# A change to a kernel

A Trainium2 kernel in Tile for eight cores. Each change is traced through the code before it is run; then its result is given, and at the end why.

## The inputs

From the reference program:

~~~python
kernel_name = 'mk_flamingo_gated_d1_seqx_r2_091c78'
~~~

The reference program's inputs, by name, type and shape, before any split over the cores:

~~~text
x: bfloat16 [16, 256, 512]
ctx_1024: bfloat16 [16, 256, 512]
g_xattn: bfloat16 [1]
g_ffn: bfloat16 [1]
L0_xattn_Wq: bfloat16 [512, 512]
L0_xattn_Wk: bfloat16 [512, 512]
L0_xattn_Wv: bfloat16 [512, 512]
L0_xattn_Wo: bfloat16 [512, 512]
L0_xattn_bo: bfloat16 [512]
L0_ffn_router_w: bfloat16 [512, 8]
L0_ffn_w_gate: bfloat16 [8, 512, 256]
L0_ffn_w_up: bfloat16 [8, 512, 256]
L0_ffn_w_down: bfloat16 [8, 256, 512]
L0_ffn_ws_gate: bfloat16 [512, 512]
L0_ffn_ws_up: bfloat16 [512, 512]
L0_ffn_ws_down: bfloat16 [512, 512]
~~~

## The kernel

This version passes the check below.

~~~python
from concourse import mybir, bass
from concourse.libnrt import PhysicalAddress, get_dma_mask_from_physical, logical_to_physical_core_id
from concourse.masks import make_identity
BF = mybir.dt.bfloat16
F32 = mybir.dt.float32
AF = mybir.ActivationFunctionType
ALU = mybir.AluOpType
AX = mybir.AxisListType
SCALE = float(1.0 / (32.0 ** 0.5))
NEG = -1.0e30
def input_shard_spec():
    cores = ("core_a", "core_b", "hbm")
    return {"x": (cores, None, None), "ctx_1024": (cores, None, None)}
def kernel(tc, ins, outs):
    nc = tc.nc
    x, ctx, out = ins["x"], ins["ctx_1024"], outs[0]
    from contextlib import ExitStack
    with ExitStack() as st:
        sb = st.enter_context(tc.sbuf_pool(name="sb", bufs=1))
        wk = st.enter_context(tc.sbuf_pool(name="wk", bufs=2))
        ps = st.enter_context(tc.psum_pool(name="ps", bufs=1))
        dr = st.enter_context(tc.tile_pool(name="dr", bufs=1, space=bass.MemoryType.DRAM))
        def bank(dtype=F32, shape=None, tag="m", bufs=2, name="m"):
            return ps.tile(shape or [128, 512], dtype, tag=tag, bufs=bufs, name=name)
        every = []
        PE = mybir.EngineType.PE
        warm = sb.tile([128, 512], BF, name="warm")
        nc.vector.memset(warm[:], 0.0)
        half = sb.tile([128, 4], F32, name="half")
        nc.vector.memset(half[:], -0.5)
        tdum = sb.tile([128, 1], F32, name="tdum")
        nc.scalar.activation(out=tdum[:], in_=half[:, 0:1], func=AF.Exp)
        ident = sb.tile([128, 128], BF, name="ident")
        make_identity(nc, ident[:])
        maskU = sb.tile([128, 2, 128], BF, name="maskU")
        nc.gpsimd.memset(maskU[:], 0.0)
        nc.gpsimd.affine_select(
            out=maskU[:], in_=maskU[:], pattern=[[0, 2], [-1, 128]], compare_op=ALU.is_ge,
            fill=NEG, base=0, channel_multiplier=1,
        )
        xs = sb.tile([128, 4, 512], BF, name="xs")
        cT = [sb.tile([128, 4, 256], BF, name=f"cT{b}") for b in range(2)]
        xv = x.rearrange("b (t p) d -> p (b t) d", p=128)
        wkq = sb.tile([128, 8, 512], BF, name="wkq", tag="big0")
        wvo = sb.tile([128, 8, 512], BF, name="wvo", tag="big1")
        wT = {"k": wkq[:, 0:4, :], "q": wkq[:, 4:8, :], "v": wvo[:, 0:4, :], "o": wvo[:, 4:8, :]}
        wraw = {"q": sb.tile([128, 2, 512], BF, name="wraw")[:]}
        gx = sb.tile([128, 2], BF, name="gx")
        bo = sb.tile([128, 512], BF, name="bo")
        rw = sb.tile([128, 4, 8], BF, name="rw")
        wsg = sb.tile([128, 4, 512], BF, name="wsg")
        wsu = sb.tile([128, 4, 512], BF, name="wsu")
        wsd = sb.tile([128, 4, 512], BF, name="wsd")
        cflat = ctx.rearrange("b t d -> (b t) d")
        qv = ins["L0_xattn_Wq"].rearrange("(a p) d -> p a d", p=128)
        nc.sync.dma_start(out=xs[:, 0, :], in_=xv[:, 0, :])
        nc.scalar.dma_start(out=xs[:, 1, :], in_=xv[:, 1, :])
        nc.sync.dma_start_transpose(out=wT["k"][:, :, 0:256], in_=ins["L0_xattn_Wk"][0:256, :])
        nc.scalar.dma_start(out=wraw["q"], in_=qv[:, 0:2, :])
        nc.sync.dma_start_transpose(out=cT[0][:], in_=cflat[0:256, :])
        nc.sync.dma_start_transpose(out=wT["k"][:, :, 256:512], in_=ins["L0_xattn_Wk"][256:512, :])
        nc.scalar.dma_start(out=xs[:, 2:4, :], in_=xv[:, 2:4, :])
        nc.sync.dma_start_transpose(out=wT["v"], in_=ins["L0_xattn_Wv"][:, :])
        nc.sync.dma_start_transpose(out=wT["q"][:, :, 256:512], in_=ins["L0_xattn_Wq"][256:512, :])
        nc.sync.dma_start_transpose(out=cT[1][:], in_=cflat[256:512, :])
        nc.sync.dma_start_transpose(out=wT["o"], in_=ins["L0_xattn_Wo"][:, :])
        nc.gpsimd.dma_start(out=gx[:, 0:1], in_=ins["g_xattn"].rearrange("(a o) -> a o", a=1).broadcast_to([128, 1]))
        nc.gpsimd.dma_start(out=gx[:, 1:2], in_=ins["g_ffn"].rearrange("(a o) -> a o", a=1).broadcast_to([128, 1]))
        nc.gpsimd.dma_start(out=rw[:], in_=ins["L0_ffn_router_w"].rearrange("(a p) e -> p a e", p=128))
        nc.gpsimd.dma_start(out=bo[:], in_=ins["L0_xattn_bo"].rearrange("(a o) -> a o", a=1).broadcast_to([128, 512]))
        wg, wu, wd = [], [], []
        for e in range(8):
            g = sb.tile([128, 4, 256], BF, name=f"wg{e}")
            u = sb.tile([128, 4, 256], BF, name=f"wu{e}")
            wg.append(g)
            wu.append(u)
        def load_gu():
            nc.sync.dma_start(out=wsg[:], in_=ins["L0_ffn_ws_gate"].rearrange("(a p) f -> p a f", p=128))
            yield 1
            nc.sync.dma_start(out=wsu[:], in_=ins["L0_ffn_ws_up"].rearrange("(a p) f -> p a f", p=128))
            yield 1
            for e in range(8):
                nc.sync.dma_start(out=wg[e][:], in_=ins["L0_ffn_w_gate"][e].rearrange("(a p) f -> p a f", p=128))
                yield 1
                nc.sync.dma_start(out=wu[e][:], in_=ins["L0_ffn_w_up"][e].rearrange("(a p) f -> p a f", p=128))
                yield 1
        gu_loads = load_gu()
        for e in range(0, 8, 2):
            wd.append(sb.tile([128, 2, 2, 512], BF, name=f"wd{e}"))
        def load_down():
            nc.gpsimd.dma_start(out=wsd[:], in_=ins["L0_ffn_ws_down"].rearrange("(a p) f -> p a f", p=128))
            for e2 in range(4):
                nc.gpsimd.dma_start(
                    out=wd[e2][:], in_=ins["L0_ffn_w_down"][2 * e2 : 2 * e2 + 2].rearrange("e (a p) d -> p e a d", p=128)
                )
        def evac(out_ap, in_ap, eng):
            if eng == "a":
                nc.scalar.copy(out=out_ap, in_=in_ap)
            else:
                nc.vector.tensor_copy(out=out_ap, in_=in_ap)
        def ln_stats(src, name):
            mv = sb.tile([128, 2], F32, name=f"mv{name}")
            bs = wk.tile([128, 6], F32, name="bs")
            nc.vector.bn_stats(out=bs[:], in_=src)
            nc.vector.bn_aggr(out=mv[:], in_=bs[:])
            rs = sb.tile([128, 1], F32, name=f"rs{name}")
            nc.vector.tensor_scalar(out=rs[:], in0=mv[:, 1:2], scalar1=1e-5, scalar2=None, op0=ALU.add)
            nc.gpsimd.tensor_tensor(out=rs[:], in0=rs[:], in1=half[:, 0:1], op=ALU.pow)
            return mv, rs
        def ln_stats2(srcs, name):
            mv = [sb.tile([128, 2], F32, name=f"mv{name}{t}") for t in range(2)]
            rs = [sb.tile([128, 1], F32, name=f"rs{name}{t}") for t in range(2)]
            bs = [wk.tile([128, 6], F32, name="bs") for t in range(2)]
            def first(t):
                nc.vector.bn_stats(out=bs[t][:], in_=srcs[t])
            def aggr(t):
                nc.vector.bn_aggr(out=mv[t][:], in_=bs[t][:])
            def last(t):
                nc.vector.tensor_scalar(out=rs[t][:], in0=mv[t][:, 1:2], scalar1=1e-5, scalar2=None, op0=ALU.add)
                nc.gpsimd.tensor_tensor(out=rs[t][:], in0=rs[t][:], in1=half[:, 0:1], op=ALU.pow)
            return first, aggr, last, list(zip(mv, rs))
        def ln_norm(src, st_, dst):
            mv, rs = st_
            nc.vector.tensor_scalar(
                out=dst, in0=src, scalar1=mv[:, 0:1], scalar2=rs[:, 0:1], op0=ALU.subtract, op1=ALU.mult
            )
        def transpose_tok(src, dst, eng, tags="mm", qs=(0, 1)):
            for q in qs:
                pt = bank(BF, [128, 2, 256], tag=tags[q])
                for k2 in range(2):
                    kd = 2 * q + k2
                    for t in range(2):
                        nc.tensor.transpose(
                            pt[:, k2, t * 128 : (t + 1) * 128], src[:, t, kd * 128 : (kd + 1) * 128], ident[:]
                        )
                evac(dst[q][:], pt[:], eng[q])
        def flip_dma(src, dst):
            for t in range(2):
                nc.sync.dma_start_transpose(out=dst[:, :, t * 128 : (t + 1) * 128], in_=src[:, t, :])
        def transpose_w(n, half_, tag, eng):
            pt = bank(BF, [128, 4, 256], tag=tag)
            for kd in range(4):
                for o in range(2):
                    nc.tensor.transpose(
                        pt[:, kd, o * 128 : (o + 1) * 128], wraw[n][:, 2 * half_ + o, kd * 128 : (kd + 1) * 128], ident[:]
                    )
            dst = wT[n][:, :, half_ * 256 : (half_ + 1) * 256]
            if eng == "b":
                evac(dst[:, 0:2, :], pt[:, 0:2, :], "v")
                evac(dst[:, 2:4, :], pt[:, 2:4, :], "a")
            else:
                evac(dst, pt[:], eng)
            yield 530
        xT = [[sb.tile([128, 2, 256], BF, name=f"xT0_{q}") for q in range(2)], sb.tile([128, 4, 256], BF, name="xT1")]
        heads = {}
        vA = [sb.tile([128, 2, 16, 33], BF, name=f"vA{b}") for b in range(2)]
        xn = sb.tile([128, 4, 512], BF, name="xn", tag="cw1")
        for b in range(2):
            nc.gpsimd.memset(vA[b][:, :, :, 32:33], 1.0)
        def proj_T(n, b, hp, eng, tag="m", split=False):
            n_og = 1 if split else 2
            for g0 in range(2 * hp, 2 * hp + 2, n_og):
                p = bank(F32, [128, n_og, 256], tag=tag)
                dst = sb.tile([128, n_og, 256], BF, name=f"{n}T{b}_{g0}")
                for o2 in range(n_og):
                    og = g0 + o2
                    for kd in range(4):
                        nc.tensor.matmul(
                            p[:, o2, :], lhsT=wT[n][:, kd, og * 128 : (og + 1) * 128],
                            rhs=cT[b][:, kd, :] if n == "k" else half_of(xT[b], kd),
                            start=(kd == 0), stop=(kd == 3),
                        )
                    heads[n, b, og] = dst[:, o2, :]
                    if o2 < n_og - 1:
                        yield 525
                if n == "k":
                    evac(dst[:], p[:], eng)
                elif eng == "a":
                    nc.scalar.mul(out=dst[:], in_=p[:], mul=SCALE)
                else:
                    nc.vector.tensor_scalar(out=dst[:], in0=p[:], scalar1=SCALE, scalar2=None, op0=ALU.mult)
                yield 525
        def proj_v(b, t, eng, tag="m", h0=0, nh=16):
            p = bank(F32, [128, nh * 32], tag=tag)
            for kd in range(4):
                nc.tensor.matmul(
                    p[:], lhsT=cT[b][:, kd, t * 128 : (t + 1) * 128], rhs=wT["v"][:, kd, h0 * 32 : (h0 + nh) * 32],
                    start=(kd == 0), stop=(kd == 3),
                )
                if kd == 1:
                    yield 33 * nh
            evac(vA[b][:, t, h0 : h0 + nh, 0:32], p[:].rearrange("p (h d) -> p h d", h=nh), eng)
            yield 33 * nh
        def half_of(tiles, kd):
            return tiles[kd // 2][:, kd % 2, :] if isinstance(tiles, list) else tiles[:, kd, :]
        def run(g):
            for _ in g:
                pass
        ysb = [sb.tile([128, 2, 512], BF, name=f"ysb{b}") for b in range(2)]
        COLS = (slice(0, 128), slice(128, 384))
        def att_S(u):
            att_S1(u)
            att_max(u, 0)
            att_max(u, 1)
            att_exp(u)
        def att_S1(u):
            b, og, hf = u["id"]
            rs = (2 * hf, 2 * hf + 1)
            S = ps.tile([128, 2, 512], F32, tag="s", bufs=2, name="s")
            for i, r in enumerate(rs):
                nc.tensor.matmul(
                    S[:, i, :].rearrange("p (a k) -> p a k", a=4)[:, 0:3:2, :], lhsT=ident[:], rhs=maskU[:],
                    start=True, stop=False, skip_group_check=True,
                )
            for i, r in enumerate(rs):
                sl = slice(32 * r, 32 * r + 32)
                nc.tensor.matmul(
                    S[:, i, 0:128], lhsT=heads["q", b, og][sl, 0:128], rhs=heads["k", b, og][sl, 0:128],
                    start=False, stop=True, tile_position=(32 * r, 0), skip_group_check=True,
                )
            for i, r in enumerate(rs):
                sl = slice(32 * r, 32 * r + 32)
                nc.tensor.matmul(
                    S[:, i, 128:384], lhsT=heads["q", b, og][sl, 128:256], rhs=heads["k", b, og][sl, 0:256],
                    start=False, stop=True, tile_position=(32 * r, 0), skip_group_check=True,
                )
            u["S"] = S
            u["E"] = wk.tile([128, 2, 384], BF, name="E_", bufs=4)
        def att_max(u, t):
            u["m", t] = wk.tile([128, 2], F32, name=f"m{t}", bufs=3)
            nc.vector.tensor_reduce(
                out=u["m", t][:], in_=u["S"][:, :, COLS[t]], axis=AX.X, op=ALU.max, negate=True
            )
        def att_exp(u):
            for t in range(2):
                for i in range(2):
                    nc.scalar.activation(
                        out=u["E"][:, i, COLS[t]], in_=u["S"][:, i, COLS[t]], func=AF.Exp, bias=u["m", t][:, i : i + 1]
                    )
        def att_T(u, eng):
            u["P"] = wk.tile([128, 2, 384], BF, name="P", bufs=4)
            if eng == "dma":
                nc.sync.dma_start_transpose(
                    out=u["P"][:].rearrange("p h (c q) -> p (h c) q", c=3), in_=u["E"][:].rearrange("p h k -> p (h k)")
                )
                return
            pp = bank(BF, [128, 2, 384], tag="a")
            for i in range(2):
                for k3 in range(3):
                    nc.tensor.transpose(pp[:, i, k3 * 128 : (k3 + 1) * 128], u["E"][:, i, k3 * 128 : (k3 + 1) * 128], ident[:])
            evac(u["P"][:], pp[:], eng)
        def att_V(u, tag="a"):
            b, og, hf = u["id"]
            P = u["P"]
            Y = bank(F32, [128, 2, 2, 33], tag=tag)
            for i in range(2):
                h = og * 4 + 2 * hf + i
                nc.tensor.matmul(Y[:, 0, i, :], lhsT=P[:, i, 0:128], rhs=vA[b][:, 0, h, :], start=True, stop=True)
                nc.tensor.matmul(Y[:, 1, i, :], lhsT=P[:, i, 128:256], rhs=vA[b][:, 0, h, :], start=True, stop=False)
                nc.tensor.matmul(Y[:, 1, i, :], lhsT=P[:, i, 256:384], rhs=vA[b][:, 1, h, :], start=False, stop=True)
            rc = wk.tile([128, 2, 2, 1], F32, name="rc", bufs=3)
            nc.vector.reciprocal(out=rc[:], in_=Y[:, :, :, 32:33])
            nc.vector.tensor_tensor(
                out=ysb[b][:, :, (og * 4 + 2 * hf) * 32 : (og * 4 + 2 * hf + 2) * 32].rearrange("p a (h d) -> p a h d", h=2),
                in0=Y[:, :, :, 0:32], in1=rc[:].broadcast_to([128, 2, 2, 32]), op=ALU.mult,
            )
        tg = sb.tile([128, 2], F32, name="tg")
        xb = sb.tile([128, 4, 512], F32, name="xb", tag="big2")
        tgbo = sb.tile([128, 512], F32, name="tgbo")
        yT = [[sb.tile([128, 2, 256], BF, name=f"yT0_{q}") for q in range(2)], sb.tile([128, 4, 256], BF, name="yT1")]
        x2 = [sb.tile([128, 2, 512], F32, name=f"x2_{b}") for b in range(2)]
        x2n = [sb.tile([128, 2, 512], BF, name=f"x2n{b}") for b in range(2)]
        x2T = [[sb.tile([128, 2, 256], BF, name=f"x2T0_{q}") for q in range(2)], sb.tile([128, 4, 256], BF, name="x2T1")]
        wbc = [None, None]
        def post_steps(b):
            keep = {}
            def flip(src, dst, qs=(0, 1)):
                if b == 0:
                    transpose_tok(src, dst, "vv" if dst is yT[b] else "va", qs=qs)
                else:
                    flip_dma(src, dst)
            def s0(qs=(0, 1)):
                flip(ysb[b], yT[b], qs)
            def s1(t):
                p = bank(tag="ma"[b or t])
                for kd in range(4):
                    nc.tensor.matmul(
                        p[:], lhsT=half_of(yT[b], kd)[:, t * 128 : (t + 1) * 128], rhs=wT["o"][:, kd, :],
                        start=(kd == 0), stop=(kd == 3),
                    )
                nc.vector.scalar_tensor_tensor(
                    out=x2[b][:, t, :], in0=p[:], scalar=tg[:, 0:1], in1=xb[:, 2 * b + t, :], op0=ALU.mult, op1=ALU.add
                )
                if t == 0:
                    keep["f"] = ln_stats2([x2[b][:, k, :] for k in range(2)], f"f{b}")
                first, aggr, last, st_ = keep["f"]
                if t == 0:
                    first(0)
                else:
                    aggr(0)
                    first(1)
                    last(0)
                    aggr(1)
                    last(1)
                    keep[0], keep[1] = st_
            def s1b(ts_=(0, 1)):
                for t in ts_:
                    ln_norm(x2[b][:, t, :], keep[t], x2n[b][:, t, :])
            def s2():
                flip(x2n[b], x2T[b])
            wts = sb.tile([128, 2, 8], BF, name=f"wts{b}")
            def s3():
                lp = bank(F32, [128, 2, 8], tag="a")
                for t in range(2):
                    for kd in range(4):
                        nc.tensor.matmul(
                            lp[:, t, :], lhsT=half_of(x2T[b], kd)[:, t * 128 : (t + 1) * 128], rhs=rw[:, kd, :],
                            start=(kd == 0), stop=(kd == 3),
                        )
                lg = sb.tile([128, 2, 8], F32, name=f"lg{b}")
                nc.vector.tensor_copy(out=lg[:], in_=lp[:])
                srt = sb.tile([128, 2, 8], F32, name=f"srt{b}")
                ew = sb.tile([128, 2, 8], F32, name=f"ew{b}")
                sm = sb.tile([128, 2], F32, name=f"sm{b}")
                for t in range(2):
                    nc.vector.max(out=srt[:, t, :], in_=lg[:, t, :])
                nm = sb.tile([128, 2], F32, name=f"nm{b}")
                nc.vector.tensor_scalar(out=nm[:], in0=srt[:, :, 0], scalar1=-1.0, scalar2=None, op0=ALU.mult)
                for t in range(2):
                    nc.scalar.activation(
                        out=ew[:, t, :], in_=lg[:, t, :], func=AF.Exp, bias=nm[:, t : t + 1], accum_out=sm[:, t : t + 1]
                    )
                keep.update(lg=lg, srt=srt, ew=ew, sm=sm)
            def s3b():
                lg, srt, ew, sm = keep["lg"], keep["srt"], keep["ew"], keep["sm"]
                rsm = sb.tile([128, 2], F32, name=f"rsm{b}")
                nc.vector.reciprocal(out=rsm[:], in_=sm[:])
                for t in range(2):
                    nc.vector.scalar_tensor_tensor(
                        out=ew[:, t, :], in0=lg[:, t, :], scalar=srt[:, t, 5:6], in1=ew[:, t, :], op0=ALU.is_ge, op1=ALU.mult
                    )
                    nc.vector.tensor_scalar(
                        out=wts[:, t, :], in0=ew[:, t, :], scalar1=rsm[:, t : t + 1], scalar2=None, op0=ALU.mult
                    )
                wbc[b] = sb.tile([128, 8, 256], BF, name=f"wbc{b}", tag=f"cw{b}")
            def s4():
                pt = bank(BF, [8, 2, 128], tag="a")
                for t in range(2):
                    nc.tensor.transpose(pt[:, t, :], wts[:, t, :], ident[:])
                wT8 = sb.tile([8, 256], BF, name=f"wT8{b}")
                nc.vector.tensor_copy(out=wT8[:], in_=pt[:].rearrange("e t p -> e (t p)"))
                wd8 = dr.tile([8, 256], BF, name=f"wd8{b}")
                nc.sync.dma_start(out=wd8[:], in_=wT8[:])
                nc.sync.dma_start(
                    out=wbc[b][:].rearrange("p e t -> p (e t)"),
                    in_=wd8[:].rearrange("(o e) t -> o (e t)", o=1).broadcast_to([128, 2048]),
                )
            return s0, s1, s1b, s2, s3, s3b, s4
        hs = [sb.tile([128, 20, 256], BF, name=f"hs{b}", tag=f"big{3 + b}") for b in range(2)]
        def glu(b, k, tanh, own, pool_scale):
            wg_, wu_, f0, dst, e = (wsg, wsu, 256 * k, 2 * k, None) if k < 2 else (wg[k - 2], wu[k - 2], 0, 2 * k, k - 2)
            if own:
                g = bank(F32, [128, 2, 256])[:]
                u = bank(F32, [128, 2, 256])[:]
            else:
                gu = ps.tile([128, 2, 2, 256], F32, tag="s", bufs=2, name="s")
                g, u = gu[:, 0], gu[:, 1]
            def mm(w_, o, ft):
                fs = slice(f0 + ft * 128, f0 + (ft + 1) * 128)
                for kd in range(4):
                    nc.tensor.matmul(o[:, ft, :], lhsT=w_[:, kd, fs], rhs=half_of(x2T[b], kd), start=(kd == 0), stop=(kd == 3))
            s = wk.tile([128, 2, 256], BF, name="s_act", bufs=3)
            def act():
                if tanh:
                    th = wk.tile([128, 2, 256], F32, name="th", bufs=2)
                    nc.scalar.activation(out=th[:], in_=g, func=AF.Tanh, scale=0.5)
                    return th
                nc.scalar.activation(out=s[:], in_=g, func=AF.Silu)
            mm(wg_, g, 0)
            yield 525
            mm(wg_, g, 1)
            if own:
                th = act()
            yield 525
            mm(wu_, u, 0)
            yield 525
            mm(wu_, u, 1)
            if not own:
                th = act()
            if tanh:
                nc.vector.scalar_tensor_tensor(out=s[:], in0=th[:], scalar=1.0, in1=g, op0=ALU.add, op1=ALU.mult)
            sc = 0.5
            h = hs[b][:, dst : dst + 2, :] if e is None else wk.tile([128, 2, 256], BF, name="h", bufs=5)[:]
            if tanh:
                nc.vector.scalar_tensor_tensor(out=h, in0=u, scalar=sc, in1=s[:], op0=ALU.mult, op1=ALU.mult)
            else:
                nc.vector.tensor_tensor(out=h, in0=u, in1=s[:], op=ALU.mult)
            if e is not None:
                for ft in range(2):
                    (nc.gpsimd if pool_scale else nc.vector).tensor_tensor(
                        out=hs[b][:, dst + ft, :], in0=h[:, ft, :], in1=wbc[b][:, e, :], op=ALU.mult
                    )
            yield 525
        oc = [sb.tile([128, 512 if i < 3 else 256], BF, name=f"oc{i}") for i in range(5)]
        every.extend(sb.tile([128, 7, 512], BF, name=f"ev{c}", tag=f"big{c}") for c in range(3))
        PIECES = ((0, 0, 0, 512), (0, 1, 0, 512), (1, 0, 0, 512), (1, 1, 0, 256), (1, 1, 256, 256))
        def down(k):
            b, t, c0, n = PIECES[k]
            p = bank(F32, [128, n])
            ts_ = slice(t * 128, (t + 1) * 128)
            for j in range(20):
                rhs = wsd[:, j, c0 : c0 + n] if j < 4 else wd[(j - 4) // 4][:, (j - 4) // 2 % 2, (j - 4) % 2, c0 : c0 + n]
                nc.tensor.matmul(p[:], lhsT=hs[b][:, j, ts_], rhs=rhs, start=(j == 0), stop=(j == 19))
                if j % 2 == 1 and j < 19:
                    yield n
            nc.vector.scalar_tensor_tensor(
                out=oc[k][:], in0=p[:], scalar=tg[:, 1:2], in1=x2[b][:, t, c0 : c0 + n], op0=ALU.mult, op1=ALU.add
            )
            yield n
        def chain(*gs):
            for g in gs:
                yield from g
        def call(f, *a):
            f(*a)
            yield 500
        def pump(g, ns):
            while ns > 0:
                got = next(g, None)
                if got is None:
                    return
                ns -= got
        ET = mybir.EngineType
        mctx = tc.manual_schedule(engines={ET.PE, ET.DVE, ET.Activation, ET.Pool})
        mctx.__enter__()
        def heat(n):
            wps = bank(tag="a")
            for _ in range(n):
                nc.tensor.matmul(wps[:], lhsT=warm[:, 0:128], rhs=warm[:], start=True, stop=True)
        heat(10)
        ln0 = [ln_stats(xs[:, t, :], f"1_{t}") for t in range(2)]
        run(transpose_w("q", 0, "m", "a"))
        for t in range(2):
            ln_norm(xs[:, t, :], ln0[t], xn[:, t, :])
        transpose_tok(xn[:, 0:2, :], xT[0], "va", "ma")
        heat(2)
        run(proj_T("k", 0, 0, "a", tag="a"))
        run(proj_T("q", 0, 0, "v", split=True))
        units = [{"id": (b, og, hf)} for b in range(2) for og in range(4) for hf in range(2)]
        att_S(units[0])
        att_S(units[1])
        run(proj_T("k", 0, 1, "a"))
        ln1 = [ln_stats(xs[:, t, :], f"1_{t}") for t in (2, 3)]
        mctx.__exit__(None, None, None)
        mctx = tc.manual_schedule(engines={ET.PE, ET.Pool, ET.SP})
        mctx.__enter__()
        nc.scalar.activation(out=tg[:], in_=gx[:], func=AF.Tanh)
        fill = chain(
            proj_v(0, 0, "v"), proj_T("q", 0, 1, "a"), proj_v(0, 1, "v"), proj_T("k", 1, 0, "a"), proj_T("q", 1, 0, "a"),
            proj_T("k", 1, 1, "a"), proj_T("q", 1, 1, "a"), proj_v(1, 0, "a"), proj_v(1, 1, "a"),
        )
        p0 = post_steps(0)
        p1 = post_steps(1)
        moe0 = chain(*[glu(0, k, True, k < 2, True) for k in range(10)])
        BY_PE = (0, 1, 7)
        def t_dma(i):
            att_T(units[i], "dma")
            next(gu_loads, None)
            if i >= 10:
                next(gu_loads, None)
        for i in range(7):
            if i == 0:
                pump(fill, 350)
            if i == 2:
                flip_dma(xn[:, 2:4, :], xT[1])
            att_T(units[i], "va"[i] if i in BY_PE else "dma")
            if i >= 2:
                next(gu_loads, None)
            if i == 1:
                for t in (2, 3):
                    ln_norm(xs[:, t, :], ln1[t - 2], xn[:, t, :])
            att_S(units[i + 2])
            if i == 0:
                pump(fill, 350)
                nc.gpsimd.tensor_scalar(out=tgbo[:], in0=bo[:], scalar1=tg[:, 0:1], scalar2=None, op0=ALU.mult)
                for t in range(4):
                    nc.gpsimd.tensor_tensor(out=xb[:, t, :], in0=xs[:, t, :], in1=tgbo[:], op=ALU.add)
            elif i == 1:
                pump(fill, 2100)
            elif i == 2:
                pump(fill, 1050)
                att_V(units[0])
                att_V(units[1])
            else:
                pump(fill, 350)
                att_V(units[i - 2])
                if i < 6:
                    pump(fill, 350)
        mctx.__exit__(None, None, None)
        mctx = tc.manual_schedule(engines={ET.PE, ET.Pool, ET.SP, ET.DVE})
        mctx.__enter__()
        p0[0]((0,))
        pump(fill, 350)
        att_T(units[7], "a")
        att_S(units[9])
        att_V(units[5])
        att_S1(units[10])
        att_V(units[6])
        att_V(units[7], tag="m")
        att_max(units[10], 0)
        att_max(units[10], 1)
        att_exp(units[10])
        t_dma(8)
        pump(fill, 350)
        p0[0]((1,))
        t_dma(9)
        att_S(units[11])
        p0[1](0)
        p0[1](1)
        t_dma(10)
        p0[2]((0,))
        att_S1(units[12])
        att_max(units[12], 0)
        p0[2]((1,))
        att_max(units[12], 1)
        att_exp(units[12])
        run(fill)
        att_V(units[8])
        t_dma(11)
        att_S1(units[13])
        p0[3]()
        att_max(units[13], 0)
        att_max(units[13], 1)
        att_exp(units[13])
        att_V(units[9])
        mctx.__exit__(None, None, None)
        mctx = tc.manual_schedule(engines={ET.PE, ET.Pool, ET.SP})
        mctx.__enter__()
        for i in range(12, 18):
            if i < 16:
                t_dma(i)
            if i + 2 < 16:
                att_S(units[i + 2])
            pump(moe0, 700)
            att_V(units[i - 2])
            if i < 15:
                p0[i - 8]()
            pump(moe0, 700)
        for _ in gu_loads:
            pass
        p1[0]()
        load_down()
        pump(moe0, 4200)
        p1[1](0)
        p1[1](1)
        rest = chain(moe0, down(0), down(1))
        pump(rest, 5200)
        p1[2]()
        p1[3]()
        pump(rest, 5200)
        p1[4]()
        pump(rest, 1050)
        p1[5]()
        pump(rest, 1050)
        p1[6]()
        run(rest)
        moe1 = chain(*[glu(1, k, False, False, False) for k in range(10)])
        ov = out.rearrange("(r b) (t p) d -> b t p r d", b=2, t=2)
        every.extend(sb.tile([128, 7, 256], BF, name=f"ev{c}") for c in (3, 4))
        with tc.collective(replica_groups=[list(range(8))], shared_outs=[e[:] for e in every], sems=4) as cc:
            def phys(arm, rank):
                first = arm.logical - arm.logical % 8
                return logical_to_physical_core_id(first + rank, arm.node_id_4, trn_type="TRN2")
            def piece(k, r0, r1):
                b, t, c0, n = PIECES[k]
                return ov[b, t][:, r0:r1, c0 : c0 + n]
            def ship(sem, ks):
                for k in ks:
                    nc.scalar.dma_start(out=piece(k, 0, 1), in_=oc[k][:])
                dsts = [every[k][:] for k in ks]
                for arm in tc.SwitchCoreId([ET.Pool, ET.SP], n=256):
                    rank = arm.logical % 8
                    root = phys(arm, 0)
                    if rank == 0:
                        cc.wait_entry_barrier(synchronizes=dsts)
                        total = sum(
                            bin(get_dma_mask_from_physical(phys(arm, r), root)).count("1") for r in range(1, 8)
                        )
                        cc.wait_inc(cc.sems[sem], total * len(ks), acquire=dsts)
                        for k in ks:
                            nc.sync.dma_start(out=piece(k, 1, 8), in_=every[k][:])
                    else:
                        pa = PhysicalAddress.from_phys(root, node_id=arm.node_id_4)
                        for k in ks:
                            cc.remote_dma(
                                every[k][:, rank - 1, :], oc[k][:], remote_sem=cc.sems[sem],
                                pid=pa.pnc, routing_id=pa.rid,
                                dma_engine_mask=get_dma_mask_from_physical(int(arm.pa.phys), root),
                            )
            pump(moe1, 4200)
            ship(0, [0, 1])
            run(moe1)
            run(down(2))
            ship(1, [2])
            run(down(3))
            ship(2, [3])
            run(down(4))
            ship(3, [4])
        mctx.__exit__(None, None, None)
~~~

## The check

Each version is built for the chip and then run in the instruction-level simulator with its race detector on. The run must end, and the outputs must be finite and agree with the reference within bounds. A version can fail by a data race, a semaphore race, a deadlock, NaN or inf, wrong values, a read of memory that it has not written, or a refusal by the build. The simulator fills memory that was never written with NaN and refuses most reads of bytes that still belong to an earlier tile. Tile gives a tile its slot at its first write; tiles of one tag take their slots in the order in which the code first writes them, while other ready work may be reordered; a deadlock over slots is found when the kernel is built. The race detector takes semaphore waits and drains, with what follows from them, as order. Queue order serves between TensorE's matmuls and transposes, except in the row-tile case below; on another engine it does not order a compute instruction's write after an earlier compute instruction's read, whatever the distance. It also counts as data races, when nothing orders them, two engines on one PSUM bank and 32-partition quadrant, reads included; two matmuls from different row tiles of one tiling mode into one bank and quadrant; and two Pool instructions in which different Q7 cores both read or both write the same 16 partitions, the cores being counted from each operand's start partition. A wait on an engine's compute instruction covers its earlier compute instructions. Most reads of SBUF or PSUM bytes last written under another tensor's name are refused, padding included.

## Change 1, to the kernel above

~~~diff
--- before.py
+++ after.py
@@ -456,7 +456,7 @@
         nc.scalar.activation(out=tg[:], in_=gx[:], func=AF.Tanh)
         fill = chain(
             proj_v(0, 0, "v"), proj_T("q", 0, 1, "a"), proj_v(0, 1, "v"), proj_T("k", 1, 0, "a"), proj_T("q", 1, 0, "a"),
-            proj_T("k", 1, 1, "a"), proj_T("q", 1, 1, "a"), proj_v(1, 0, "a"), proj_v(1, 1, "a"),
+            proj_T("k", 1, 1, "a"), proj_v(1, 0, "a"), proj_T("q", 1, 1, "a"), proj_v(1, 1, "a"),
         )
         p0 = post_steps(0)
         p1 = post_steps(1)
@@ -491,9 +491,10 @@
                 att_V(units[0])
                 att_V(units[1])
             else:
-                pump(fill, 350)
+                if i < 6:
+                    pump(fill, 350)
                 att_V(units[i - 2])
-                if i < 6:
+                if i < 5:
                     pump(fill, 350)
         mctx.__exit__(None, None, None)
         mctx = tc.manual_schedule(engines={ET.PE, ET.Pool, ET.SP, ET.DVE})
@@ -517,16 +518,16 @@
         p0[1](0)
         p0[1](1)
         t_dma(10)
+        run(fill)
         p0[2]((0,))
         att_S1(units[12])
         att_max(units[12], 0)
         p0[2]((1,))
         att_max(units[12], 1)
         att_exp(units[12])
-        run(fill)
+        att_S1(units[13])
         att_V(units[8])
         t_dma(11)
-        att_S1(units[13])
         p0[3]()
         att_max(units[13], 0)
         att_max(units[13], 1)
@@ -536,15 +537,17 @@
         mctx = tc.manual_schedule(engines={ET.PE, ET.Pool, ET.SP})
         mctx.__enter__()
         for i in range(12, 18):
+            if i == 12:
+                p0[4]()
+            pump(moe0, 700)
             if i < 16:
                 t_dma(i)
             if i + 2 < 16:
                 att_S(units[i + 2])
             pump(moe0, 700)
             att_V(units[i - 2])
-            if i < 15:
+            if i in (13, 14):
                 p0[i - 8]()
-            pump(moe0, 700)
         for _ in gu_loads:
             pass
         p1[0]()
~~~

### Trace

1. The hunks in order.
- Hunk 1 swaps `proj_v(1, 0, "a")` and `proj_T("q", 1, 1, "a")` in `fill`: tag "m" banks, `vA[1]`, `heads["q",1,2..3]`.
- Hunk 2 removes two `pump(fill, 350)` calls, the first at i = 6 and the trailing one at i = 5.
- Hunk 3 moves `run(fill)` up before `p0[2]((0,))`, and `att_S1(units[13])` up before `att_V(units[8])`: tags "m", "s".
- Hunk 4 moves `p0[4]()` to the top of trip 12, runs both `pump(moe0, 700)` calls before `att_V`, and puts `p0[5]`, `p0[6]` at the end of trips 13 and 14: `wts`, `wbc[0]`, `hs[0]`, tags "a", "s", "m".

2. Hunks 1 and 2, by count. Each `fill` member yields twice, about 525 each, and `pump(fill, 350)` takes one yield. Trip 0 takes 2 (v(0,0)), trip 1 takes 4 (q(0,1), v(0,1)), trip 2 takes 2 (k(1,0)), trip 3 takes 2 (q(1,0)), trip 4 takes 2 (k(1,1)). Trip 5 now takes 1, the first half of v(1,0). Trip 6 takes none. Its `att_S(units[8])` has id (1,0,0) and needs q and k of og 0, finished in trips 2 and 3. Closed.

3. Then `p0[0]((0,))` and `pump(fill, 350)` finish v(1,0); the pump after `t_dma(8)` does the first half of q(1,1). Units 9, 10 and 11 use og 0 and 1 only. Does `att_S1(units[12])`, id (1,2,0), come before q(1,1) is evacuated? `run(fill)` now stands above it and completes q(1,1) and v(1,1). `att_V(units[8])` reads `vA[1]` both t halves, also after `run(fill)`. Closed by the moved line.

4. Can the half-open q(1,1) bank starve tag "m" (2 slots)? While it is open, `p0[0]((1,))` takes the other slot, evacuated by `evac(dst[q][:], pt[:], eng[q])`, and `p0[1](0)` then takes that slot after the release. `run(fill)` finishes q, whose `nc.scalar.mul` releases its slot, before v(1,1) needs one. No wait points forward.

5. `att_S1(units[13])` earlier: tag "s" has 2 slots. S12 holds one; S11's reads are all emitted by `att_S(units[11])`. E has 4 buffers: E13 needs E9, already read by `t_dma(9)`. P11 needs P7 released by `att_V(units[7], tag="m")`, emitted earlier. Closed.

6. Hunk 4, trip 12: `p0[4]()` reads x2T[0], written by `p0[3]()` in the preceding section. It writes `lg`, `srt`, `ew`, `sm`. Trip 13's `p0[5]()` reads those and executes `wbc[b] = sb.tile(...)`. These two keep their order.

7. Does `glu` still meet a written `wbc[0]`? `glu` yields four times at 525. `pump(moe0, 700)` takes two (700 − 525 = 175, then −350). Two pumps a trip make one whole `glu` a trip: trip 12 does k = 0, trip 13 does k = 1, both with `e` None and no use of `wbc`. Trip 14 does k = 2, e = 0.

8. In trip 14 the first pump emits both gate matmul groups. Then comes `t_dma(14)`; `att_S` is skipped since 16 < 16 is false. The second pump emits `mm(wu_, u, 0)`, yields, then `mm(wu_, u, 1)` and everything up to the last `yield 525`. That includes
`out=hs[b][:, dst + ft, :], in0=h[:, ft, :], in1=wbc[b][:, e, :]`
on Pool. Only afterwards come `att_V(units[12])` and `p0[6]()`.

9. Who has written `wbc[0]` by then? `p0[5]()` only makes the tile, so the name is not None and Python does not fail. The sole writer is in `s4`: `nc.sync.dma_start(out=wbc[b][:].rearrange(...)`, emitted by `p0[6]()` after both pumps. Before the change the second pump stood after `p0[i - 8]()`, so the write came first. Now both ft reads precede the first write in program order. A dependency tracker sees a read with no producer, and the later DMA becomes a write after that read.

10. Does anything else fill those bytes? Tag "cw0" belongs to `wbc[0]` alone; `xn` is "cw1". The tile's slot comes at its first write, so at the read it has no written content under any name. The suspicion stands: expert 0 is scaled by never-written data.

11. Other places: trips 15 to 17 run k = 3 to 5 after `p0[6]()`, with `wbc[0]` written. The `s`-tag share between `att_S(units[14])`, `att_S(units[15])` and the `glu` of k ≥ 2 has no added open tile: k = 0 and 1 use `bank`, and `att_S` ends in `att_exp`.

12. Weighing: the counts in fill, the slots and the attention order all close. The read of `wbc[0][:, 0, :]` in trip 14 ahead of its only writer is certain on every schedule, since it is fixed by code order. The forecast is a read of unwritten memory, refused at the build's tile tracking or seen in the simulator; NaN in the output would only follow from it.

Verdict before the run: it reads memory that it has not written, or goes out of bounds (chance of passing: 3 in 100).

### Result

The version read memory that it had not written, or went out of bounds.

~~~text
concourse.bass_interp.WorkerFailure: Worker process crashed during simulation: 1 (exit code 1), 2 (exit code 1), 3 (exit code 1), 4 (exit code 1), 5 (exit code 1), 6 (exit code 1), 7 (exit code 1), 8 (exit code 1)
Worker 1 raised RuntimeError: Attempt to read data for sbuf tensor wbc0_979 (id: 188) accessed memory that's uninitialized
(The other workers' errors are in this exception's `raised`, and on stderr.)
~~~

## Trying a fix

Step 9 already found this fault: `wbc0_979` is `wbc[0]`, which the `glu` of k = 2 reads in trip 14 before `p0[6]()`. The guard `if i in (13, 14)` sets it off. The repair must emit `s4` before that `glu`, hence `s3b` one trip earlier too.

~~~diff
--- before.py
+++ after.py
@@ -547,6 +547,6 @@
             pump(moe0, 700)
             att_V(units[i - 2])
-            if i in (13, 14):
-                p0[i - 8]()
+            if i in (12, 13):
+                p0[i - 7]()
         for _ in gu_loads:
             pass
~~~

`p0[5]()` now ends trip 12, after `p0[4]()`, and `p0[6]()` ends trip 13, so the DMA into `wbc[0]` precedes every read. Its tag "a" bank is emptied by `wT8`'s copy, and the SP queue waits only on work emitted earlier. P14 and P15 still find units 10 and 11 consumed. `wbc[1]` is written before `moe1`. What remains is a hidden fault from the reordered attention and `fill` lines, whose counts close. Chance of passing: 91 in 100.

The patched version passed the check.

The run confirms that both calls now precede the first read of `wbc[0]`; no chip ran the patched version. The patch cures the fault and keeps all pumps; it gives up one of the two trips between `p0[4]()` and `p0[5]()`. "The guard `if i in (13, 14)` sets it off" is false: `p0[6]()` stood in trip 14 before too; moving the second pump ahead of it did. The try's "must emit `s4` before that `glu`, hence `s3b` one trip earlier too" is too strict: by the code, `p0[6]()` need only precede the last segment of that `glu`, so a call ahead of the second pump of trip 14 would do, with `p0[5]()` left at the end of trip 13 (not run). No other place needs mending; no hunk ran alone.

## Why change 1 failed

The rule that never-written memory may as a rule not be read comes from the check's text. Before the change the second pump of each trip stood after `p0[i - 8]()`, so the write came ahead of the Pool multiply. The result on a chip would be wrong too (not run): by the code, expert 0 of batch 0 would be scaled by leftover SBUF bytes, and the late DMA would not correct `hs[0]`.

The trace in hindsight. The forecast was right, by the true cause; steps 7 to 9 decided it. Recounted, the fill yields are 2, 4, 2, 2, 2, 1 and 0 over trips 0 to 6, as step 2 implies, and the slot arguments in steps 4 and 5 match the printed tags.

Step 12 left open whether the build or the simulator would object; the message settles that as the simulator. Step 9's remark on what a dependency tracker sees rests on builder behaviour, and the finding does not need it. The doubts closed in steps 2 to 5 concern code that the patched version keeps unchanged, and that version passed.

To carry over. When a change moves generator pumps across the step that fills a tile, count the yields by trip and check that the first resumed segment that reads the tile comes after the call that writes it, not merely after the call that creates it.
